# A change to a kernel

A Trainium2 kernel in Tile for eight cores. Each change is traced through the code before it is run; then its result is given, and at the end why.

## The inputs

From the reference program:

~~~python
kernel_name = 'mk_adj_resnorm_d4_adj_r2_817e0f'
~~~

The reference program's inputs, by name, type and shape, before any split over the cores:

~~~text
x: bfloat16 [2048, 256]
adj: bfloat16 [2048, 2048]
L0_gnn_W: bfloat16 [4, 64, 64]
L0_gnn_V: bfloat16 [4, 2, 64, 1]
L0_gnn_enc_bn_gamma: bfloat16 [256]
L0_gnn_enc_bn_beta: bfloat16 [256]
L0_gnn_enc_mlp_W: bfloat16 [256, 256]
L0_gnn_enc_mlp_b: bfloat16 [256]
L0_gnn_enc_mlp_bn_gamma: bfloat16 [256]
L0_gnn_enc_mlp_bn_beta: bfloat16 [256]
L0_gnn_dec_mlp_W: bfloat16 [256, 256]
L0_gnn_dec_mlp_b: bfloat16 [256]
L0_gnn_dec_mlp_bn_gamma: bfloat16 [256]
L0_gnn_dec_mlp_bn_beta: bfloat16 [256]
L1_gnn_W: bfloat16 [256, 256]
L2_gnn_Wq: bfloat16 [256, 256]
L2_gnn_bq: bfloat16 [256]
L2_gnn_Wk: bfloat16 [256, 256]
L2_gnn_bk: bfloat16 [256]
L2_gnn_Wv: bfloat16 [256, 256]
L2_gnn_bv: bfloat16 [256]
L3_gnn_W: bfloat16 [256, 256]
L3_gnn_b: bfloat16 [256]
~~~

## The kernel

This version passes the check below.

~~~python
import concourse.bass as bass
from concourse import mybir
from concourse.masks import make_identity
CORES = ("core_a", "core_b", "hbm")
AF = mybir.ActivationFunctionType
OP = mybir.AluOpType
AX = mybir.AxisListType
BF = mybir.dt.bfloat16
F32 = mybir.dt.float32
I32 = mybir.dt.int32
ET = mybir.EngineType
EPS_BN = 1e-6
EPS_LN = 1e-5
EPS_DEG = 1e-8
def input_shard_spec():
    return {"x": (CORES, None), "adj": (CORES, None)}
def kernel(tc, ins, outs):
    nc = tc.nc
    groups = [list(range(8))]
    out = outs[0]
    with tc.sbuf_pool(name="sb", bufs=1) as sb:
        def tile(shape, dt, name, tag=None, bufs=1):
            return sb.tile(shape, dt, name=name, tag=tag or name, bufs=bufs)
        recv = {}
        half = ([128, 8, 256], BF)
        for name, (shape, dt) in dict(
            f2=([128, 8, 256], BF), xw=([128, 8, 2, 4, 66], BF), st1=([128, 8, 12], F32),
            st2=([128, 8, 12], F32), h0=half, h1=half, st3=([128, 8, 12], F32), x10=half, x11=half,
            x2t0=half, x2t1=half, v=([128, 8, 2, 256], BF), x30=half, x31=half, o0=half, o1=half,
        ).items():
            recv[name] = tile(shape, dt, "g_" + name)
        names = list(recv)
        with tc.collective(replica_groups=groups, shared_outs=[t[120:128] if n == "f2" else t[:] for n, t in recv.items()], sems=len(names)) as cc:
            def gather(name, src, pattern="R p f -> S p R f", dst=None):
                sem = cc.sems[names.index(name)]
                dst = recv[name][:] if dst is None else dst
                inc = cc.remote_dma_broadcast_einops(dst, src, remote_sem=sem, repeat=pattern)
                cc.wait_inc(sem, inc, acquire=[dst])
                return recv[name]
            with tc.manual_schedule(engines={ET.PE, ET.DVE, ET.Activation}):
                body(tc, nc, sb, tile, ins, out, gather, recv)
def body(tc, nc, sb, tile, ins, out, gather, recv):
    V, S, PE, G = nc.vector, nc.scalar, nc.tensor, nc.gpsimd
    def ts(out, in0, s1, op0, s2=None, op1=None):
        if op1 is None:
            V.tensor_scalar(out=out, in0=in0, scalar1=s1, scalar2=None, op0=op0)
        else:
            V.tensor_scalar(out=out, in0=in0, scalar1=s1, scalar2=s2, op0=op0, op1=op1)
    def tt(out, a, b, op, eng=None):
        (eng or V).tensor_tensor(out=out, in0=a, in1=b, op=op)
    def stt(out, a, s, b, op0, op1):
        V.scalar_tensor_tensor(out=out, in0=a, scalar=s, in1=b, op0=op0, op1=op1)
    wl = tile([128, 2, 64], BF, "wl")
    nc.scalar.dma_start(out=wl[:], in_=ins["L0_gnn_W"][:, :, :].rearrange("(c h) d e -> (h d) c e", h=2))
    vb = tile([128, 2, 2, 64], BF, "vb")
    for hh, eng in enumerate((nc.sync, nc.scalar)):
        eng.dma_start(out=vb[hh * 64:(hh + 1) * 64].rearrange("p c k e -> p c (k e)"),
                      in_=ins["L0_gnn_V"][:, :, :, :].rearrange("(c t) k d o -> t c (k d o)", t=2)[hh:hh + 1].to_broadcast([64, 2, 128]))
    x = tile([128, 2, 256], BF, "x")
    nc.sync.dma_start(out=x[:], in_=ins["x"][:, :].rearrange("(c p) f -> p c f", p=128))
    adj = tile([128, 2, 2048], BF, "adj")
    for q in range(2):
        nc.sync.dma_start(out=adj[:, :, q * 1024:(q + 1) * 1024], in_=ins["adj"][:, q * 1024:(q + 1) * 1024].rearrange("(c p) j -> p c j", p=128))
    wnames = ["L0_gnn_enc_mlp_W", "L0_gnn_dec_mlp_W", "L1_gnn_W", "L2_gnn_Wq", "L2_gnn_Wk", "L2_gnn_Wv", "L3_gnn_W"]
    vec_names = ["L0_gnn_enc_bn_gamma", "L0_gnn_enc_bn_beta", "L0_gnn_enc_mlp_b", "L0_gnn_enc_mlp_bn_gamma",
                 "L0_gnn_enc_mlp_bn_beta", "L0_gnn_dec_mlp_b", "L0_gnn_dec_mlp_bn_gamma", "L0_gnn_dec_mlp_bn_beta",
                 "L2_gnn_bq"]
    nv = len(vec_names)
    wall = tile([128, len(wnames), 2, 256], BF, "wall")
    wload = {n: wall[:, k] for k, n in enumerate(wnames)}
    vecs = tile([16, 256], BF, "vecs")
    rows = tile([1, 2, 256], BF, "rows")
    ones = tile([128, 128], BF, "ones")
    V.memset(ones[:], 1.0)
    warm = tile([128, 2], F32, "warm")
    S.activation(warm[:], ones[:, 0:2], AF.Sigmoid)
    ident = tile([128, 128], BF, "ident")
    make_identity(nc, ident[:])
    f2g = recv["f2"]
    G.memset(f2g[0:96], 0.0)
    G.memset(f2g[96:120], 0.0)
    wv = tile([128, 2, 3, 128], BF, "wv")
    V.memset(wv[:], 0.0)
    bd = tile([128, 2, 128], BF, "bd")
    V.memset(bd[:], 0.0)
    xwo = tile([128, 2, 4, 66], BF, "xwo")
    V.memset(xwo[:, :, :, 64:66], 1.0)
    identf = tile([128, 8], F32, "identf")
    V.tensor_copy(identf[:], ident[:, 120:128])
    onecol = tile([128, 1], F32, "onecol")
    V.tensor_reduce(out=onecol[:], in_=identf[:, 4:8], axis=AX.X, op=OP.add)
    ident2 = tile([128, 128], BF, "ident2")
    ts(ident2[:], ident[:], 2.0, OP.mult)
    with tc.psum_pool(name="psA", bufs=1) as ps:
        def ptile(shape, dt, tag, bufs):
            return ps.tile(shape, dt, name=tag, tag=tag, bufs=bufs)
        def small(shape, dt):
            return ptile(shape, dt, "small", 2)
        px = small([128, 2, 2, 128], BF)
        for fc in range(2):
            for c in range(2):
                PE.transpose(px[:, fc, c, :], x[:, c, fc * 128:(fc + 1) * 128], ident[:])
        xt = tile([128, 2, 256], BF, "xt")
        S.copy(xt[:], px[:].rearrange("p a b c -> p a (b c)"))
        wvm = tile([128, 2, 2, 64], F32, "wvm")
        wvr = tile([128, 2, 2], F32, "wvr")
        tt(wvm[:], vb[:], wl[:].unsqueeze(2).to_broadcast([128, 2, 2, 64]), OP.mult)
        V.tensor_reduce(out=wvr[:], in_=wvm[:], axis=AX.X, op=OP.add)
        wvf = wv[:].rearrange("p a k b -> p (a k b)")
        for hh in range(2):
            rws = slice(hh * 64, (hh + 1) * 64)
            o = 120 + hh
            V.tensor_copy(wvf[rws, o:o + 387:386], wvr[rws, :, 1])
        for hh in range(2):
            rws = slice(hh * 64, (hh + 1) * 64)
            o = (1 + hh) * 128 + 124 + hh
            V.tensor_copy(wvf[rws, o:o + 387:386], wvr[rws, :, 0])
        p = small([128, 256], F32)
        for c in range(2):
            PE.matmul(p[:], lhsT=wv[:, c, 0, :], rhs=xt[:, c, :], start=(c == 0), stop=(c == 1))
        f2 = tile([128, 256], BF, "f2")
        ts(f2[:], p[:], onecol[:, 0:1], OP.add)
        gather("f2", f2[120:128], dst=f2g[120:128])
        f1 = tile([128, 4, 256], BF, "f1", "f1")
        for c in range(2):
            p = small([128, 2, 256], F32)
            for hh in range(2):
                PE.matmul(p[:, hh, :], lhsT=wv[:, c, 1 + hh, :], rhs=xt[:, c, :], start=True, stop=True)
            if c == 0:
                tt(f1[:, 0:2, :], p[:], identf[:, 0:2].unsqueeze(2).to_broadcast([128, 2, 256]), OP.add)
            else:
                for hh in range(2):
                    S.activation(f1[:, 2 + hh, :], p[:, hh, :], AF.Identity, bias=identf[:, 2 + hh:3 + hh])
        for hh in range(2):
            rws = slice(hh * 64, (hh + 1) * 64)
            V.tensor_copy(bd[rws, :, hh * 64:(hh + 1) * 64], wl[rws, :, :])
        p = small([128, 2, 2, 128], F32)
        for c in range(2):
            for fc in range(2):
                PE.matmul(p[:, c, fc, :], lhsT=xt[:, fc, c * 128:(c + 1) * 128], rhs=bd[:, fc, :], start=True, stop=True)
        S.copy(xwo[:, :, :, 0:64], p[:].rearrange("p c f (h d) -> p c (f h) d", d=64))
        xwg = gather("xw", xwo[:], pattern="R p c h d -> S p R c h d")
        V.memset(wall[:, :, 0, 0:1], 0.0)
        for n in wnames[:2]:
            nc.sync.dma_start(out=wload[n], in_=ins[n][:, :].rearrange("(c p) f -> p c f", p=128))
        for k, n in enumerate(vec_names):
            nc.sync.dma_start(out=vecs[k:k + 1, :], in_=ins[n][:].unsqueeze(0))
        for n in wnames[2:]:
            nc.sync.dma_start(out=wload[n], in_=ins[n][:, :].rearrange("(c p) f -> p c f", p=128))
        for k, n in enumerate(("L2_gnn_bv", "L3_gnn_b")):
            nc.sync.dma_start(out=rows[:, k, :], in_=ins[n][:].unsqueeze(0))
        adjt = tile([128, 16, 256], BF, "adjt")
        def adj_transpose(q, c, copy):
            p = small([128, 4, 128], BF)
            for k in range(4):
                jc = 4 * q + k
                PE.transpose(p[:, k, :], adj[:, c, jc * 128:(jc + 1) * 128], ident[:])
            copy(adjt[:, 4 * q:4 * q + 4, c * 128:(c + 1) * 128], p[:])
        et = [tile([128, 16, 256], BF, "et%d" % h) for h in range(4)]
        nm01 = tile([128, 16, 256], BF, "nm01")
        dg = [tile([128, 2, 128], BF, "dg%d" % h) for h in range(4)]
        nmax = tile([128, 4, 2], BF, "nmax")
        wrow = tile([128, 4, 2], BF, "wrow")
        mxs, zs = {}, {}
        def z_group(g):
            h, q = divmod(g, 4)
            z = ptile([128, 4, 256], F32, "z", 2)
            for k in range(4):
                jc = 4 * q + k
                PE.matmul(z[:, k, :], lhsT=f2g[:, jc // 2, (jc % 2) * 128:(jc % 2 + 1) * 128], rhs=f1[:, h, :], start=True, stop=True)
            S.activation(et[h][:, 4 * q:4 * q + 4, :], z[:], AF.Sigmoid)
        def prod(h, q, eng=None):
            sl = slice(4 * q, 4 * q + 4)
            tt(et[h][:, sl, :], et[h][:, sl, :], adjt[:, sl, :], OP.mult, eng)
        def tree(h, n, eng=None):
            if n == 8:
                mx = mxs[h] = tile([128, 8, 256], BF, "mx%d" % h, "mx", 2)
                tt(mx[:], et[h][:, 0:8, :], et[h][:, 8:16, :], OP.max, eng)
            else:
                mx = mxs[h]
                tt(mx[:, 0:n, :], mx[:, 0:n, :], mx[:, n:2 * n, :], OP.max, eng)
        pmx = {}
        def max_transpose(h):
            p = pmx[h] = small([128, 2, 128], BF)
            for c in range(2):
                PE.transpose(p[:, c, :], mxs[h][:, 0, c * 128:(c + 1) * 128], ident[:])
        def max_diag(h):
            nm = tile([128, 2], F32, "nm%d" % h)
            V.tensor_reduce(out=nm[:], in_=pmx[h][:], axis=AX.X, op=OP.max, negate=True)
            ts(nmax[:, h, :], nm[:], 0.0, OP.min)
            for c in range(2):
                ts(dg[h][:, c, :], ident[:], nmax[:, h, c:c + 1], OP.mult)
        mbs = {}
        def max_bcast(h):
            p = small([128, 256], F32)
            PE.matmul(p[:], lhsT=ones[:], rhs=dg[h][:].rearrange("p c i -> p (c i)"), start=True, stop=True)
            mb = mbs[h] = tile([128, 256], BF, "mb%d" % h)
            V.tensor_copy(mb[:], p[:])
        def sub(h, q):
            sl = slice(4 * q, 4 * q + 4)
            tt(et[h][:, sl, :], et[h][:, sl, :], mbs[h][:].unsqueeze(1).to_broadcast([128, 4, 256]), OP.add)
        def exp_sb(h, q):
            S.activation(et[h][:, 8 * q:8 * q + 8, :], et[h][:, 8 * q:8 * q + 8, :], AF.Exp)
        def exp_ps(h, q):
            db = dg[h][:].rearrange("p c i -> p (c i)").unsqueeze(1).to_broadcast([128, 2, 256])
            z = ptile([128, 4, 256], F32, "z", 2)
            for k in range(2):
                jc = 4 * q + 2 * k
                PE.matmul(z[:, 2 * k:2 * k + 2, :], lhsT=ident[:], rhs=et[h][:, jc:jc + 2, :], start=True, stop=False)
                PE.matmul(z[:, 2 * k:2 * k + 2, :], lhsT=ones[:], rhs=db, start=False, stop=True)
            S.activation(et[h][:, 4 * q:4 * q + 4, :], z[:], AF.Exp)
        acc, nmx = [], []
        def nonedge(c, qs):
            if 0 in qs:
                nmx.append(ptile([128, 4, 66], F32, "acc", 2))
            for jc in qs:
                PE.matmul(nmx[c][:], lhsT=nm01[:, jc, c * 128:(c + 1) * 128],
                          rhs=xwg[:, jc // 2, jc % 2, :, :].rearrange("p h d -> p (h d)"), start=(jc == 0), stop=(jc == 15))
        def att(h, c):
            if len(acc) <= c:
                acc.append(ptile([128, 4, 66], F32, "acc", 2))
            for jc in range(16):
                PE.matmul(acc[c][:, h, 0:65], lhsT=et[h][:, jc, c * 128:(c + 1) * 128],
                          rhs=xwg[:, jc // 2, jc % 2, h, 0:65], start=(jc == 0), stop=(jc == 15))
        nmxs = tile([128, 2, 4, 66], F32, "nmxs")
        araw = tile([128, 2, 4, 66], F32, "araw")
        def correct(h):
            for c in range(2):
                stt(araw[:, c, h, 0:65], nmxs[:, c, h, 0:65], wrow[:, h, c:c + 1], acc[c][:, h, 0:65], OP.mult, OP.subtract)
        r = tile([128, 2, 4], F32, "r")
        flag = tile([128, 2], F32, "flag")
        xa = tile([128, 2, 4, 64], BF, "xa")
        def finish(h0, h1):
            ts(r[:, :, h0:h1], araw[:, :, h0:h1, 64], -0.5, OP.min)
            V.reciprocal(r[:, :, h0:h1], r[:, :, h0:h1])
            for c in range(2):
                tt(xa[:, c, h0:h1], araw[:, c, h0:h1, 0:64], r[:, c, h0:h1].unsqueeze(2).to_broadcast([128, h1 - h0, 64]), OP.mult)
        def edge_only(h, q, eng=None):
            sl = slice(4 * q, 4 * q + 4)
            tt(et[h][:, sl, :], et[h][:, sl, :], nm01[:, sl, :], OP.mult, eng)
        adj_transpose(0, 0, V.tensor_copy)
        adj_transpose(0, 1, V.tensor_copy)
        z_group(0)
        z_group(1)
        for q in range(1, 4):
            for c in range(2):
                adj_transpose(q, c, V.tensor_copy)
            z_group(q + 1)
        for q in range(4):
            prod(0, q)
        ts(nm01[:], adjt[:], 0.0, OP.is_equal)
        for g in range(5, 10):
            z_group(g)
        tree(0, 8)
        prod(1, 0)
        tree(0, 4)
        tree(0, 2)
        prod(1, 1)
        tree(0, 1)
        for q in range(4):
            nonedge(0, range(4 * q, 4 * q + 4))
            z_group(10 + q)
        max_transpose(0)
        max_diag(0)
        prod(1, 2)
        prod(1, 3)
        z_group(14)
        max_bcast(0)
        z_group(15)
        tree(1, 8)
        for q in range(4):
            prod(2, q, G)
        sub(0, 0)
        tree(1, 4)
        sub(0, 1)
        tree(1, 2)
        V.tensor_copy(nmxs[:, 0], nmx[0][:])
        tree(1, 1)
        nonedge(1, range(0, 16))
        max_transpose(1)
        max_diag(1)
        sub(0, 2)
        sub(0, 3)
        V.tensor_copy(nmxs[:, 1], nmx[1][:])
        for q in range(2):
            exp_sb(0, q)
        exp_ps(1, 0)
        exp_ps(1, 1)
        prod(3, 2, G)
        prod(3, 3, G)
        prod(3, 0)
        prod(3, 1)
        tree(3, 8)
        tree(3, 4)
        tree(3, 2)
        tree(3, 1)
        for c in range(2):
            att(0, c)
        exp_ps(1, 2)
        exp_ps(1, 3)
        max_transpose(3)
        max_diag(3)
        tree(2, 8)
        tree(2, 4)
        tree(2, 2)
        tree(2, 1)
        S.activation(wrow[:, 0:2, :], nmax[:, 0:2, :], AF.Exp)
        exp_ps(3, 0)
        exp_ps(3, 1)
        for c in range(2):
            att(1, c)
        exp_ps(3, 2)
        exp_ps(3, 3)
        max_transpose(2)
        max_diag(2)
        max_bcast(2)
        for q in range(4):
            sub(2, q)
        ts(nm01[:], nm01[:], 0.0, OP.is_equal)
        S.activation(wrow[:, 2:4, :], nmax[:, 2:4, :], AF.Exp)
        for q in range(2):
            exp_sb(2, q)
        for q in range(4):
            edge_only(0, q, G)
        correct(0)
        correct(1)
        finish(0, 2)
        for c in range(2):
            att(3, c)
        pd = small([128, 2], F32)
        for c in range(2):
            for jc in range(16):
                PE.matmul(pd[:, c:c + 1], lhsT=adjt[:, jc, c * 128:(c + 1) * 128], rhs=ones[:, 0:1], start=(jc == 0), stop=(jc == 15))
        dd = tile([128, 4], F32, "dd")
        ts(dd[:, 0:2], pd[:], 1.0, OP.add)
        ts(dd[:, 2:4], pd[:], EPS_DEG, OP.add)
        for c in range(2):
            att(2, c)
        correct(3)
        correct(2)
        finish(2, 4)
    with tc.psum_pool(name="psB", bufs=1, reuse_waits="tile") as ps:
        def small(shape, dt):
            return ps.tile(shape, dt, name="small", tag="small", bufs=4)
        def big(shape, dt):
            return ps.tile(shape, dt, name="big", tag="big", bufs=2)
        def wtile(shape, dt):
            return ps.tile(shape, dt, name="wt", tag="wt", bufs=1)
        hp = ps.tile([128, 512], F32, name="heat", tag="heat", bufs=1)
        def heat(n, gate=None):
            if gate is not None:
                PE.matmul(hp[0:1, 0:8], lhsT=gate.bitcast(BF)[:, 1:2], rhs=adj[:, 0, 0:8], start=True, stop=True)
            for k in range(n):
                PE.matmul(hp[:], lhsT=ident[:], rhs=adj[:, k % 2, 0:512], start=True, stop=True)
        def transposed(n):
            wt = tile([128, 2, 256], BF, "t_" + n)
            p = wtile([128, 2, 2, 128], BF)
            for a in range(2):
                for b in range(2):
                    PE.transpose(p[:, b, a, :], wload[n][:, a, b * 128:(b + 1) * 128], ident[:])
            S.copy(wt[:], p[:].rearrange("p a b c -> p a (b c)"))
            return wt
        def to_cols(src):
            res = []
            for fc in range(2):
                p = small([128, 2, 128], BF)
                for c in range(2):
                    PE.transpose(p[:, c, :], src[:, c, fc * 128:(fc + 1) * 128], ident[:])
                res.append(p[:].rearrange("p a b -> p (a b)"))
            return res
        def rsqrt_steps(out, var, eps, fold, name):
            n = out.shape[1]
            t = tile([128, 6, n], F32, name + "_rs")
            v, y, f, u, q = (t[:, k, :] for k in range(5))
            return [
                lambda: ts(v, var, eps, OP.add) if isinstance(eps, float) else tt(v, var, eps, OP.add),
                lambda: ts(y.bitcast(I32), v.bitcast(I32), -0.5, OP.mult, float(0x5F1FFFF9), OP.add),
                lambda: tt(u, y, y, OP.mult),
                lambda: ts(f, y, -0.6941095198745708, OP.mult) if fold is None else stt(f, y, -0.6941095198745708, fold, OP.mult, OP.mult),
                lambda: tt(u, u, v, OP.mult),
                lambda: stt(q, u, -3.346113, u, OP.add, OP.mult),
                lambda: stt(q, q, 4.440480, u, OP.add, OP.mult),
                lambda: stt(out, q, -3.533617, f, OP.add, OP.mult),
            ]
        def rsqrt(out, var, eps, fold, name):
            for step in rsqrt_steps(out, var, eps, fold, name):
                step()
        p = wtile([128, 2, 16], BF)
        for c in range(2):
            PE.transpose(p[:, c, 0:nv], vecs[0:nv, c * 128:(c + 1) * 128], ident[0:nv, 0:nv])
        vt = tile([128, 2, 16], F32, "vt")
        S.copy(vt[:, :, 0:nv], p[:, :, 0:nv])
        def vec(n):
            return vt[:, :, vec_names.index(n)]
        def bn_send(tag, srcs):
            st = tile([128, 2, 6], F32, "st_" + tag)
            for c in range(2):
                V.bn_stats(st[:, c, :], srcs[c])
            return gather(tag, st[:].rearrange("p a b -> p (a b)"))
        def bn_coef(tag, g, gamma, beta):
            mv = tile([128, 2, 2], F32, "mv_" + tag)
            sc = tile([128, 2], F32, "s_" + tag)
            nmean = tile([128, 2], F32, "nmean_" + tag)
            gv = g[:].rearrange("p r (c k) -> p c r k", c=2)
            for c in range(2):
                V.bn_aggr(mv[:, c, :], gv[:, c])
            heat(4, mv[:, 1, 1:2])
            steps = rsqrt_steps(sc[:], mv[:, :, 1], EPS_BN, vec(gamma), "bn_" + tag)
            for step in steps[:2]:
                step()
            ts(nmean[:], mv[:, :, 0], -1.0, OP.mult)
            for step in steps[2:]:
                step()
            t = tile([128, 2], F32, "t_" + tag)
            for c in range(2):
                stt(t[:, c:c + 1], nmean[:, c:c + 1], sc[:, c:c + 1], vec(beta)[:, c:c + 1], OP.mult, OP.add)
            return [sc[:, c:c + 1] for c in range(2)], [t[:, c:c + 1] for c in range(2)]
        def affine(dst, src, s, t):
            ts(dst[:, 0, :], src[0], s[0], OP.mult, t[0], OP.add)
            S.activation(dst[:, 1, :], src[1], AF.Identity, bias=t[1], scale=s[1])
        def linear_t(w, src, add=None):
            res = []
            for ec in range(2):
                p = small([128, 256], F32)
                if add is not None:
                    PE.matmul(p[:], lhsT=ident[:], rhs=add[:, ec, :], start=True, stop=False)
                for k in range(2):
                    PE.matmul(p[:], lhsT=w[:, k, ec * 128:(ec + 1) * 128], rhs=src[:, k, :], start=(add is None and k == 0), stop=(k == 1))
                res.append(p)
            return res
        def elu(dst, u, full, b, name):
            m = tile([128, 2, 256], F32, name + "_m", "elu_m", 1)
            e = tile([128, 2, 256], F32, name + "_e", "elu_e", 1)
            d = tile([128, 2, 256], F32, name + "_d", "elu_d", 1)
            if b is None:
                ts(m[:, 0], u[0][:], 0.0, OP.min)
                S.activation(m[:, 1], u[1][:], AF.Relu, scale=-1.0)
                bm = [-1.0, -1.0]
            else:
                ts(m[:, 0], u[0][:], b[0][:, 0:1], OP.add, 0.0, OP.min)
                S.activation(m[:, 1], u[1][:], AF.Relu, bias=b[2][:, 1:2], scale=-1.0)
                bm = [b[1][:, c:c + 1] for c in range(2)]
            heat(3, m[:, 0, 0:1])
            S.activation(e[:, 0], m[:, 0], AF.Exp)
            S.activation(e[:, 1], m[:, 1], AF.Exp, scale=-1.0)
            stt(d[:, 0], full[0][:], bm[0], m[:, 0], OP.add, OP.subtract)
            stt(d[:, 1], full[1][:], bm[1], m[:, 1], OP.add, OP.add)
            for c in range(2):
                tt(dst[:, c], d[:, c], e[:, c], OP.add)
        def bias_cols(n):
            t = tile([128, 2, 2], F32, "b_" + n)
            ts(t[:, 0, :], vec(n), -1.0, OP.add)
            ts(t[:, 1, :], vec(n), -1.0, OP.mult)
            return vec(n), t[:, 0, :], t[:, 1, :]
        xct = to_cols(xa[:].rearrange("p c h d -> p c (h d)"))
        g1 = bn_send("st1", xct)
        wenct = transposed("L0_gnn_enc_mlp_W")
        wdect = transposed("L0_gnn_dec_mlp_W")
        wqt = transposed("L2_gnn_Wq")
        wkt = transposed("L2_gnn_Wk")
        heat(2)
        for q in range(4):
            edge_only(2, q, G)
        ddi = tile([128, 4], F32, "ddi")
        steps = rsqrt_steps(ddi[:], dd[:], 0.0, None, "deg")
        for k in range(2):
            edge_only(1, k)
            for step in steps[4 * k:4 * k + 4]:
                step()
        s1, t1 = bn_coef("st1", g1, "L0_gnn_enc_bn_gamma", "L0_gnn_enc_bn_beta")
        xnt = tile([128, 2, 256], BF, "xnt")
        affine(xnt, xct, s1, t1)
        benc = bias_cols("L0_gnn_enc_mlp_b")
        bdec = bias_cols("L0_gnn_dec_mlp_b")
        u = linear_t(wenct, xnt)
        full = linear_t(wenct, xnt, xnt)
        for q in range(2, 4):
            edge_only(1, q)
        ht = tile([128, 2, 256], BF, "ht")
        elu(ht, u, full, benc, "elu1")
        hr = tile([128, 2, 256], BF, "hr")
        hg = []
        for c in range(2):
            p = small([128, 2, 128], BF)
            for fc in range(2):
                PE.transpose(p[:, fc, :], ht[:, fc, c * 128:(c + 1) * 128], ident[:])
            (V.tensor_copy if c else S.copy)(hr[:, c, :], p[:].rearrange("p a b -> p (a b)"))
            hg.append(gather("h%d" % c, hr[:, c, :]))
            if c == 0:
                g2 = bn_send("st2", [ht[:, c, :] for c in range(2)])
        for q in range(4):
            edge_only(3, q)
        w3t = transposed("L3_gnn_W")
        heat(3)
        p = wtile([128, 2, 128], BF)
        for c in range(2):
            PE.transpose(p[:, c, :], bd[:, c, :], ident[:])
        bdt = tile([128, 2, 128], BF, "bdt")
        S.copy(bdt[:], p[:])
        ts(flag[:], araw[:, :, 0, 64], -0.5, OP.is_lt)
        rp = tile([128, 2, 4], F32, "rp")
        stt(rp[:], r[:], -1.0, flag[:].unsqueeze(2).to_broadcast([128, 2, 4]), OP.mult, OP.mult)
        dfl = tile([128, 2, 128], BF, "dfl")
        for c in range(2):
            ts(dfl[:, c, :], ident[:], flag[:, c:c + 1], OP.mult)
        pf = wtile([128, 256], F32)
        PE.matmul(pf[:], lhsT=ones[:], rhs=dfl[:].rearrange("p c i -> p (c i)"), start=True, stop=True)
        s2, t2 = bn_coef("st2", g2, "L0_gnn_enc_mlp_bn_gamma", "L0_gnn_enc_mlp_bn_beta")
        t2f = tile([128, 2, 256], F32, "t2f", "f1")
        for c in range(2):
            ts(t2f[:, c, :], pf[:], t2[c], OP.mult)
        di = [ddi[:, k:k + 1] for k in range(4)]
        dsq = tile([128, 4], F32, "dsq")
        tt(dsq[:], dd[:], ddi[:], OP.mult)
        edd = tile([128, 4], F32, "edd")
        ts(edd[:], dd[:], EPS_LN, OP.mult)
        yr = tile([128, 2, 4, 64], BF, "yr")
        ac = [big([128, 4, 64], F32) for c in range(2)]
        for cj in range(2):
            for c in range(2):
                for h in range(4):
                    for rk in range(8):
                        PE.matmul(ac[c][:, h, :], lhsT=et[h][:, 2 * rk + cj, c * 128:(c + 1) * 128],
                                  rhs=hg[cj][:, rk, h * 64:(h + 1) * 64], start=(cj == 0 and rk == 0 and h == 0), stop=(cj == 1 and rk == 7),
                                  skip_group_check=True)
        for c in range(2):
            tt(yr[:, c], ac[c][:], rp[:, c, :].unsqueeze(2).to_broadcast([128, 4, 64]), OP.mult)
        p = to_cols(yr[:].rearrange("p c h d -> p c (h d)"))
        yt = tile([128, 2, 256], BF, "yt")
        u = []
        for c in range(2):
            stt(yt[:, c, :], p[c], s2[c], t2f[:, c, :], OP.mult, OP.add)
            u.append(small([128, 256], F32))
            PE.matmul(u[c][:], lhsT=bdt[:, c, :], rhs=yt[:, c, :], start=True, stop=True)
        yct = tile([128, 2, 256], BF, "yct")
        elu(yct, u, u, None, "elu2")
        u = linear_t(wdect, yct)
        full = linear_t(wdect, yct, yct)
        gt = tile([128, 2, 256], F32, "gt")
        elu(gt, u, full, bdec, "elu3")
        g3 = bn_send("st3", [gt[:, c, :] for c in range(2)])
        heat(3)
        s3, t3 = bn_coef("st3", g3, "L0_gnn_dec_mlp_bn_gamma", "L0_gnn_dec_mlp_bn_beta")
        zt = tile([128, 2, 256], BF, "zt")
        affine(zt, [gt[:, c, :] for c in range(2)], s3, t3)
        pre = []
        for c in range(2):
            p = big([128, 256], F32)
            PE.matmul(p[:], lhsT=ident[:], rhs=x[:, c, :], start=True, stop=False, skip_group_check=True)
            pre.append(p)
        for fc in range(2):
            for c in range(2):
                PE.matmul(pre[c][:, fc * 128:(fc + 1) * 128], lhsT=zt[:, fc, c * 128:(c + 1) * 128], rhs=ident[:],
                          start=False, stop=(fc == 1), skip_group_check=True)
        def ln_stats(pre, eps, fold, name, heat=heat):
            mv = tile([128, 2, 2], F32, name + "_mv")
            st = tile([128, 2, 6], F32, name + "_st")
            y = tile([128, 2], F32, name + "_y")
            for c in range(2):
                V.bn_stats(st[:, c, :], pre[c])
            for c in range(2):
                V.bn_aggr(mv[:, c, :], st[:, c, :])
            if name in ("ln1", "ln2", "ln3"):
                heat(4, mv[:, 1, 1:2])
            rsqrt(y[:], mv[:, :, 1], eps, fold, name)
            return [mv[:, c, 0:1] for c in range(2)], y
        def normalize(dst, pre, m, y):
            ts(dst, pre, m, OP.subtract, y, OP.mult)
        m, y = ln_stats([p[:] for p in pre], EPS_LN, ddi[:, 0:2], "ln1")
        x1s = tile([128, 2, 256], BF, "x1s")
        x1g = []
        for c in range(2):
            normalize(x1s[:, c, :], pre[c][:], m[c], y[:, c:c + 1])
            x1g.append(gather("x1%d" % c, x1s[:, c, :]))
        x1q = tile([128, 2, 256], F32, "x1q")
        yq = tile([128, 2], F32, "ln1_yq")
        tt(yq[:], y[:], dd[:, 0:2], OP.mult)
        for c in range(2):
            normalize(x1q[:, c, :], pre[c][:], m[c], yq[:, c:c + 1])
        p = wtile([128, 2, 256], F32)
        for dc in range(2):
            for ec in range(2):
                PE.matmul(p[:, dc, :], lhsT=wqt[:, ec, dc * 128:(dc + 1) * 128], rhs=wkt[:, ec, :], start=(ec == 0), stop=(ec == 1))
        mqk = tile([128, 2, 256], BF, "mqk")
        S.mul(mqk[:], p[:], 1.0 / 16.0)
        bqb = tile([128, 2], BF, "bqb")
        S.copy(bqb[:], vec("L2_gnn_bq"))
        p = wtile([128, 2], F32)
        for kc in range(2):
            for ec in range(2):
                PE.matmul(p[:, kc:kc + 1], lhsT=wkt[:, ec, kc * 128:(kc + 1) * 128], rhs=bqb[:, ec:ec + 1], start=(ec == 0), stop=(ec == 1))
        gb = tile([128, 2], F32, "gb")
        S.mul(gb[:], p[:], 1.0 / 16.0)
        p = wtile([128, 256], F32)
        PE.matmul(p[:], lhsT=ones[0:1, :], rhs=rows[:, 1, :], start=True, stop=True)
        b3b = tile([128, 256], F32, "b3b")
        S.copy(b3b[:], p[:])
        heat(3)
        def adj_times(g, own, name):
            p = [big([128, 256], F32) for fc in range(2)]
            if own is not None:
                for c in range(2):
                    for fc in range(2):
                        PE.matmul(p[fc][:, c * 128:(c + 1) * 128], lhsT=own[:, c, fc * 128:(fc + 1) * 128], rhs=ident[:],
                                  start=(c == 0), stop=False, skip_group_check=True)
            for c in range(2):
                for fc in range(2):
                    for rk in range(8):
                        PE.matmul(p[fc][:], lhsT=g[c][:, rk, fc * 128:(fc + 1) * 128], rhs=adjt[:, 2 * rk + c, :],
                                  start=(own is None and c == 0 and rk == 0), stop=(c == 1 and rk == 7), skip_group_check=True)
            yt = tile([128, 2, 256], BF, name)
            V.tensor_copy(yt[:, 0, :], p[0][:])
            S.copy(yt[:, 1, :], p[1][:])
            return yt
        def linear_r(src, w, add=()):
            ps_ = [small([128, 256], F32) for c in range(2)]
            for c in range(2):
                for k, a in enumerate(add):
                    PE.matmul(ps_[c][:], lhsT=ident[:], rhs=a[:, c, :], start=(k == 0), stop=False)
            for fc in range(2):
                for c in range(2):
                    PE.matmul(ps_[c][:], lhsT=src[:, fc, c * 128:(c + 1) * 128], rhs=w[:, fc, :], start=(fc == 0 and not add), stop=(fc == 1))
            return ps_
        y1t = adj_times(x1g, x1s, "y1t")
        p = linear_r(y1t, wload["L1_gnn_W"])
        pre = tile([128, 2, 256], F32, "pre2")
        for c in range(2):
            stt(pre[:, c, :], p[c][:], 0.0, x1q[:, c, :], OP.max, OP.add)
        m, y = ln_stats([pre[:, c, :] for c in range(2)], edd[:, 0:2], None, "ln2")
        x2b = tile([128, 2, 256], BF, "x2b")
        x2t = tile([128, 2, 2, 128], BF, "x2t")
        x2tg = []
        for c in range(2):
            normalize(x2b[:, c, :], pre[:, c, :], m[c], y[:, c:c + 1])
            p = small([128, 2, 128], BF)
            for fc in range(2):
                PE.transpose(p[:, fc, :], x2b[:, c, fc * 128:(fc + 1) * 128], ident[:])
            (V.tensor_copy if c else S.copy)(x2t[:, c], p[:])
            x2tg.append(gather("x2t%d" % c, x2t[:, c].rearrange("p a b -> p (a b)")))
        x2 = tile([128, 2, 256], F32, "x2", "gt")
        p = small([128, 2, 256], F32)
        for kc in range(2):
            for c in range(2):
                for k in range(2):
                    PE.matmul(p[:, kc, c * 128:(c + 1) * 128], lhsT=mqk[:, k, kc * 128:(kc + 1) * 128], rhs=x2t[:, c, k, :], start=(k == 0), stop=(k == 1))
        gtt = tile([128, 2, 256], BF, "gtt")
        for c in range(2):
            ts(gtt[:, c, :], p[:, c, :], gb[:, c:c + 1], OP.add)
        p = small([128, 2, 256], F32)
        for c in range(2):
            for fc in range(2):
                PE.matmul(p[:, c, :], lhsT=x2t[:, c, fc, :], rhs=wload["L2_gnn_Wv"][:, fc, :], start=(fc == 0), stop=False)
            PE.matmul(p[:, c, :], lhsT=ones[0:1, :], rhs=rows[:, 0, :], start=False, stop=True)
        vo = tile([128, 2, 256], BF, "vo")
        S.copy(vo[:], p[:])
        vg = gather("v", vo[:], pattern="R p c f -> S p R c f")
        for c in range(2):
            normalize(x2[:, c, :], pre[:, c, :], m[c], y[:, c:c + 1])
    with tc.psum_pool(name="psC", bufs=1, reuse_waits="tile") as ps:
        pt = tile([128, 16, 2, 128], BF, "pt")
        rs = tile([128, 2], F32, "rs")
        pre = tile([128, 2, 256], F32, "pre3", "x1q")
        sps, nms = {}, {}
        prs = [tile([128, 2048], BF, "pr%d" % c, "mx", 2) for c in range(2)]
        rqs = [tile([128, 4], F32, "rq%d" % c) for c in range(2)]
        mqs = [tile([128, 4], F32, "mq%d" % c) for c in range(2)]
        def score(c, q):
            cj, r4 = divmod(q, 2)
            p = sps[c, q] = ps.tile([128, 512], F32, name="s", tag="s", bufs=5)
            av = adj[:, c, :].rearrange("p (r j i) -> p r j i", j=2, i=128)[:, 4 * r4:4 * r4 + 4, cj, :]
            PE.matmul(p[:], lhsT=ident2[:], rhs=av, start=True, stop=False)
            for kc in range(2):
                kv = x2tg[cj][:].rearrange("p r (k i) -> p r k i", k=2)[:, 4 * r4:4 * r4 + 4, kc, :]
                PE.matmul(p[:], lhsT=gtt[:, kc, c * 128:(c + 1) * 128], rhs=kv, start=False, stop=(kc == 1))
            V.tensor_reduce(out=mqs[c][:, q:q + 1], in_=p[:], axis=AX.X, op=OP.max)
        def row_max(c):
            nms[c] = tile([128, 1], F32, "l2nm%d" % c)
            V.tensor_reduce(out=nms[c][:], in_=mqs[c][:], axis=AX.X, op=OP.max, negate=True)
        tps = {}
        def soft(c, q):
            S.activation(prs[c][:, q * 512:(q + 1) * 512], sps[c, q][:], AF.Exp, bias=nms[c][:, 0:1], accum_out=rqs[c][:, q:q + 1])
        def flip(c, q):
            p = ps.tile([128, 4, 128], BF, name="tp", tag="tp", bufs=2)
            for k in range(4):
                PE.transpose(p[:, k, :], prs[c][:, (4 * q + k) * 128:(4 * q + k + 1) * 128], ident[:])
            V.tensor_copy(pt[:, 4 * q:4 * q + 4, c, :], p[:])
        def attend(c):
            V.tensor_reduce(out=rs[:, c:c + 1], in_=rqs[c][:], axis=AX.X, op=OP.add)
            V.reciprocal(rs[:, c:c + 1], rs[:, c:c + 1])
            p = ps.tile([128, 256], F32, name="o", tag="o", bufs=1)
            for k in range(16):
                cj, rk = divmod(k, 8)
                PE.matmul(p[:], lhsT=pt[:, k, c, :], rhs=vg[:, rk, cj, :], start=(k == 0), stop=(k == 15))
            stt(pre[:, c, :], p[:], rs[:, c:c + 1], x2[:, c, :], OP.mult, OP.add)
        for q in range(4):
            score(0, q)
        row_max(0)
        score(1, 0)
        for q in range(4):
            soft(0, q)
            if q:
                score(1, q)
            flip(0, q)
        row_max(1)
        attend(0)
        for q in range(4):
            soft(1, q)
            flip(1, q)
        attend(1)
    with tc.psum_pool(name="psD", bufs=1, reuse_waits="tile") as ps:
        def small(shape, dt):
            return ps.tile(shape, dt, name="small", tag="small", bufs=3)
        def big(shape, dt):
            return ps.tile(shape, dt, name="big", tag="big", bufs=2)
        hp = ps.tile([128, 512], F32, name="heat", tag="heat", bufs=1)
        def heat(n, gate=None):
            if gate is not None:
                PE.matmul(hp[0:1, 0:8], lhsT=gate.bitcast(BF)[:, 1:2], rhs=adj[:, 0, 0:8], start=True, stop=True)
            for k in range(n):
                PE.matmul(hp[:], lhsT=ident[:], rhs=adj[:, k % 2, 0:512], start=True, stop=True)
        m, y = ln_stats([pre[:, c, :] for c in range(2)], EPS_LN, ddi[:, 2:4], "ln3", heat)
        x3s = tile([128, 2, 256], BF, "x3s")
        x3g = []
        for c in range(2):
            normalize(x3s[:, c, :], pre[:, c, :], m[c], y[:, c:c + 1])
            x3g.append(gather("x3%d" % c, x3s[:, c, :]))
        x3q = tile([128, 2, 256], F32, "x3q", "pre2")
        x3h = tile([128, 2, 256], BF, "x3h")
        x3l = tile([128, 2, 256], BF, "x3l")
        yq = tile([128, 2], F32, "ln3_yq")
        tt(yq[:], y[:], dd[:, 2:4], OP.mult)
        for c in range(2):
            normalize(x3q[:, c, :], pre[:, c, :], m[c], yq[:, c:c + 1])
            stt(x3q[:, c, :], b3b[:], dsq[:, 2 + c:3 + c], x3q[:, c, :], OP.mult, OP.add)
            V.tensor_copy(x3h[:, c, :], x3q[:, c, :])
            tt(x3l[:, c, :], x3q[:, c, :], x3h[:, c, :], OP.subtract)
        heat(4, x3q[:, 0, 0:1])
        y3t = adj_times(x3g, None, "y3t")
        p = linear_r(y3t, w3t, (x3h, x3l))
        m, y = ln_stats([p[c][:] for c in range(2)], edd[:, 2:4], None, "ln4")
        x4 = tile([128, 2, 256], BF, "x4")
        ov = out[:, :].rearrange("(r c p) f -> p c r f", p=128, c=2)
        for c in range(2):
            normalize(x4[:, c, :], p[c][:], m[c], y[:, c:c + 1])
            og = gather("o%d" % c, x4[:, c, :])
            nc.sync.dma_start(out=ov[:, c], in_=og[:])
~~~

## The check

Each version is built for the chip and then run in the instruction-level simulator with its race detector on. The run must end, and the outputs must be finite and agree with the reference within bounds. A version can fail by a data race, a semaphore race, a deadlock, NaN or inf, wrong values, a read of memory that it has not written, or a refusal by the build. The simulator fills memory that was never written with NaN and refuses most reads of bytes that still belong to an earlier tile. Tile gives a tile its slot at its first write; tiles of one tag take their slots in the order in which the code first writes them, while other ready work may be reordered; a deadlock over slots is found when the kernel is built.

## Change 1, to the kernel above

~~~diff
--- before.py
+++ after.py
@@ -72,6 +72,8 @@
     rows = tile([1, 2, 256], BF, "rows")
     ones = tile([128, 128], BF, "ones")
     V.memset(ones[:], 1.0)
+    wv = tile([128, 2, 3, 128], BF, "wv")
+    V.memset(wv[:], 0.0)
     warm = tile([128, 2], F32, "warm")
     S.activation(warm[:], ones[:, 0:2], AF.Sigmoid)
     ident = tile([128, 128], BF, "ident")
@@ -79,8 +81,6 @@
     f2g = recv["f2"]
     G.memset(f2g[0:96], 0.0)
     G.memset(f2g[96:120], 0.0)
-    wv = tile([128, 2, 3, 128], BF, "wv")
-    V.memset(wv[:], 0.0)
     bd = tile([128, 2, 128], BF, "bd")
     V.memset(bd[:], 0.0)
     xwo = tile([128, 2, 4, 66], BF, "xwo")
@@ -96,12 +96,18 @@
             return ps.tile(shape, dt, name=tag, tag=tag, bufs=bufs)
         def small(shape, dt):
             return ptile(shape, dt, "small", 2)
+        hz = ptile([128, 4, 256], F32, "z", 2)
+        def preheat(n):
+            for k in range(n):
+                PE.matmul(hz[:, 0:2, :], lhsT=ones[:], rhs=ones[:].unsqueeze(1).to_broadcast([128, 4, 128]), start=True, stop=True)
+        preheat(6)
         px = small([128, 2, 2, 128], BF)
         for fc in range(2):
             for c in range(2):
                 PE.transpose(px[:, fc, c, :], x[:, c, fc * 128:(fc + 1) * 128], ident[:])
         xt = tile([128, 2, 256], BF, "xt")
         S.copy(xt[:], px[:].rearrange("p a b c -> p a (b c)"))
+        preheat(2)
         wvm = tile([128, 2, 2, 64], F32, "wvm")
         wvr = tile([128, 2, 2], F32, "wvr")
         tt(wvm[:], vb[:], wl[:].unsqueeze(2).to_broadcast([128, 2, 2, 64]), OP.mult)
@@ -187,15 +193,17 @@
         def max_diag(h):
             nm = tile([128, 2], F32, "nm%d" % h)
             V.tensor_reduce(out=nm[:], in_=pmx[h][:], axis=AX.X, op=OP.max, negate=True)
+            for c in range(2):
+                ts(dg[h][:, c, :], ident[:], nm[:, c:c + 1], OP.mult, 0.0, OP.min)
             ts(nmax[:, h, :], nm[:], 0.0, OP.min)
-            for c in range(2):
-                ts(dg[h][:, c, :], ident[:], nmax[:, h, c:c + 1], OP.mult)
         mbs = {}
-        def max_bcast(h):
-            p = small([128, 256], F32)
-            PE.matmul(p[:], lhsT=ones[:], rhs=dg[h][:].rearrange("p c i -> p (c i)"), start=True, stop=True)
-            mb = mbs[h] = tile([128, 256], BF, "mb%d" % h)
-            V.tensor_copy(mb[:], p[:])
+        def max_bcast_mm(h):
+            mbs[h] = small([128, 256], F32)
+            PE.matmul(mbs[h][:], lhsT=ones[:], rhs=dg[h][:].rearrange("p c i -> p (c i)"), start=True, stop=True)
+        def max_bcast_copy(h):
+            mb = tile([128, 256], BF, "mb%d" % h)
+            V.tensor_copy(mb[:], mbs[h][:])
+            mbs[h] = mb
         def sub(h, q):
             sl = slice(4 * q, 4 * q + 4)
             tt(et[h][:, sl, :], et[h][:, sl, :], mbs[h][:].unsqueeze(1).to_broadcast([128, 4, 256]), OP.add)
@@ -216,12 +224,14 @@
             for jc in qs:
                 PE.matmul(nmx[c][:], lhsT=nm01[:, jc, c * 128:(c + 1) * 128],
                           rhs=xwg[:, jc // 2, jc % 2, :, :].rearrange("p h d -> p (h d)"), start=(jc == 0), stop=(jc == 15))
-        def att(h, c):
-            if len(acc) <= c:
-                acc.append(ptile([128, 4, 66], F32, "acc", 2))
-            for jc in range(16):
-                PE.matmul(acc[c][:, h, 0:65], lhsT=et[h][:, jc, c * 128:(c + 1) * 128],
-                          rhs=xwg[:, jc // 2, jc % 2, h, 0:65], start=(jc == 0), stop=(jc == 15))
+        def att(h, qs=range(4)):
+            for q in qs:
+                for c in range(2):
+                    if len(acc) <= c:
+                        acc.append(ptile([128, 4, 66], F32, "acc", 2))
+                    for jc in range(4 * q, 4 * q + 4):
+                        PE.matmul(acc[c][:, h, 0:65], lhsT=et[h][:, jc, c * 128:(c + 1) * 128],
+                                  rhs=xwg[:, jc // 2, jc % 2, h, 0:65], start=(jc == 0), stop=(jc == 15))
         nmxs = tile([128, 2, 4, 66], F32, "nmxs")
         araw = tile([128, 2, 4, 66], F32, "araw")
         def correct(h):
@@ -238,95 +248,76 @@
         def edge_only(h, q, eng=None):
             sl = slice(4 * q, 4 * q + 4)
             tt(et[h][:, sl, :], et[h][:, sl, :], nm01[:, sl, :], OP.mult, eng)
-        adj_transpose(0, 0, V.tensor_copy)
-        adj_transpose(0, 1, V.tensor_copy)
         z_group(0)
         z_group(1)
+        for q in range(4):
+            for c in range(2):
+                adj_transpose(q, c, V.tensor_copy)
+            if q % 2:
+                z_group(2 + q // 2)
+        prod(0, 0, G)
         for q in range(1, 4):
-            for c in range(2):
-                adj_transpose(q, c, V.tensor_copy)
-            z_group(q + 1)
-        for q in range(4):
             prod(0, q)
         ts(nm01[:], adjt[:], 0.0, OP.is_equal)
-        for g in range(5, 10):
+        for q in range(2):
+            prod(1, q, G)
+        for g in range(4, 10):
             z_group(g)
         tree(0, 8)
-        prod(1, 0)
+        prod(1, 2)
         tree(0, 4)
         tree(0, 2)
-        prod(1, 1)
+        prod(1, 3)
         tree(0, 1)
-        for q in range(4):
-            nonedge(0, range(4 * q, 4 * q + 4))
-            z_group(10 + q)
+        nonedge(0, range(0, 4))
+        z_group(10)
         max_transpose(0)
         max_diag(0)
-        prod(1, 2)
-        prod(1, 3)
-        z_group(14)
-        max_bcast(0)
-        z_group(15)
+        nonedge(0, range(4, 8))
+        z_group(11)
+        nonedge(0, range(8, 12))
+        z_group(12)
+        max_bcast_mm(0)
         tree(1, 8)
+        max_bcast_copy(0)
         for q in range(4):
             prod(2, q, G)
+        for q in range(3):
+            prod(3, q, G)
+        nonedge(0, range(12, 16))
+        z_group(13)
         sub(0, 0)
         tree(1, 4)
         sub(0, 1)
         tree(1, 2)
         V.tensor_copy(nmxs[:, 0], nmx[0][:])
         tree(1, 1)
-        nonedge(1, range(0, 16))
+        z_group(14)
         max_transpose(1)
         max_diag(1)
+        z_group(15)
         sub(0, 2)
         sub(0, 3)
+        nonedge(1, range(0, 16))
         V.tensor_copy(nmxs[:, 1], nmx[1][:])
         for q in range(2):
             exp_sb(0, q)
         exp_ps(1, 0)
         exp_ps(1, 1)
-        prod(3, 2, G)
-        prod(3, 3, G)
-        prod(3, 0)
-        prod(3, 1)
-        tree(3, 8)
-        tree(3, 4)
-        tree(3, 2)
-        tree(3, 1)
-        for c in range(2):
-            att(0, c)
+        tree(2, 8)
+        tree(2, 4)
+        prod(3, 3)
+        tree(2, 2)
+        tree(2, 1)
+        max_transpose(2)
+        max_diag(2)
+        att(0)
+        max_bcast_mm(2)
+        max_bcast_copy(2)
         exp_ps(1, 2)
         exp_ps(1, 3)
-        max_transpose(3)
-        max_diag(3)
-        tree(2, 8)
-        tree(2, 4)
-        tree(2, 2)
-        tree(2, 1)
-        S.activation(wrow[:, 0:2, :], nmax[:, 0:2, :], AF.Exp)
-        exp_ps(3, 0)
-        exp_ps(3, 1)
-        for c in range(2):
-            att(1, c)
-        exp_ps(3, 2)
-        exp_ps(3, 3)
-        max_transpose(2)
-        max_diag(2)
-        max_bcast(2)
         for q in range(4):
             sub(2, q)
-        ts(nm01[:], nm01[:], 0.0, OP.is_equal)
-        S.activation(wrow[:, 2:4, :], nmax[:, 2:4, :], AF.Exp)
-        for q in range(2):
-            exp_sb(2, q)
-        for q in range(4):
-            edge_only(0, q, G)
-        correct(0)
-        correct(1)
-        finish(0, 2)
-        for c in range(2):
-            att(3, c)
         pd = small([128, 2], F32)
         for c in range(2):
             for jc in range(16):
@@ -334,10 +325,33 @@
         dd = tile([128, 4], F32, "dd")
         ts(dd[:, 0:2], pd[:], 1.0, OP.add)
         ts(dd[:, 2:4], pd[:], EPS_DEG, OP.add)
-        for c in range(2):
-            att(2, c)
+        S.activation(wrow[:, 0:2, :], nmax[:, 0:2, :], AF.Exp)
+        for q in range(2):
+            exp_sb(2, q)
+        tree(3, 8)
+        tree(3, 4)
+        ts(nm01[:], nm01[:], 0.0, OP.is_equal)
+        tree(3, 2)
+        tree(3, 1)
+        att(1)
+        max_transpose(3)
+        max_diag(3)
+        exp_ps(3, 0)
+        exp_ps(3, 1)
+        for q in range(4):
+            edge_only(0, q, G)
+        S.activation(wrow[:, 2:4, :], nmax[:, 2:4, :], AF.Exp)
+        correct(0)
+        correct(1)
+        finish(0, 2)
+        exp_ps(3, 2)
+        exp_ps(3, 3)
+        for q in range(4):
+            edge_only(2, q, G)
+        att(2)
+        correct(2)
+        att(3)
         correct(3)
-        correct(2)
         finish(2, 4)
     with tc.psum_pool(name="psB", bufs=1, reuse_waits="tile") as ps:
         def small(shape, dt):
@@ -354,7 +368,7 @@
                 PE.matmul(hp[:], lhsT=ident[:], rhs=adj[:, k % 2, 0:512], start=True, stop=True)
         def transposed(n):
             wt = tile([128, 2, 256], BF, "t_" + n)
-            p = wtile([128, 2, 2, 128], BF)
+            p = big([128, 2, 2, 128], BF)
             for a in range(2):
                 for b in range(2):
                     PE.transpose(p[:, b, a, :], wload[n][:, a, b * 128:(b + 1) * 128], ident[:])
@@ -404,7 +418,6 @@
             gv = g[:].rearrange("p r (c k) -> p c r k", c=2)
             for c in range(2):
                 V.bn_aggr(mv[:, c, :], gv[:, c])
-            heat(4, mv[:, 1, 1:2])
             steps = rsqrt_steps(sc[:], mv[:, :, 1], EPS_BN, vec(gamma), "bn_" + tag)
             for step in steps[:2]:
                 step()
@@ -440,7 +453,7 @@
                 ts(m[:, 0], u[0][:], b[0][:, 0:1], OP.add, 0.0, OP.min)
                 S.activation(m[:, 1], u[1][:], AF.Relu, bias=b[2][:, 1:2], scale=-1.0)
                 bm = [b[1][:, c:c + 1] for c in range(2)]
-            heat(3, m[:, 0, 0:1])
+            heat(4)
             S.activation(e[:, 0], m[:, 0], AF.Exp)
             S.activation(e[:, 1], m[:, 1], AF.Exp, scale=-1.0)
             stt(d[:, 0], full[0][:], bm[0], m[:, 0], OP.add, OP.subtract)
@@ -455,18 +468,19 @@
         xct = to_cols(xa[:].rearrange("p c h d -> p c (h d)"))
         g1 = bn_send("st1", xct)
         wenct = transposed("L0_gnn_enc_mlp_W")
+        heat(1)
         wdect = transposed("L0_gnn_dec_mlp_W")
+        heat(1)
         wqt = transposed("L2_gnn_Wq")
+        heat(1)
         wkt = transposed("L2_gnn_Wk")
-        heat(2)
-        for q in range(4):
-            edge_only(2, q, G)
+        heat(1)
         ddi = tile([128, 4], F32, "ddi")
         steps = rsqrt_steps(ddi[:], dd[:], 0.0, None, "deg")
-        for k in range(2):
-            edge_only(1, k)
-            for step in steps[4 * k:4 * k + 4]:
-                step()
+        for k in range(8):
+            steps[k]()
+            if k == 1:
+                edge_only(1, 0)
         s1, t1 = bn_coef("st1", g1, "L0_gnn_enc_bn_gamma", "L0_gnn_enc_bn_beta")
         xnt = tile([128, 2, 256], BF, "xnt")
         affine(xnt, xct, s1, t1)
@@ -474,7 +488,7 @@
         bdec = bias_cols("L0_gnn_dec_mlp_b")
         u = linear_t(wenct, xnt)
         full = linear_t(wenct, xnt, xnt)
-        for q in range(2, 4):
+        for q in range(1, 3):
             edge_only(1, q)
         ht = tile([128, 2, 256], BF, "ht")
         elu(ht, u, full, benc, "elu1")
@@ -488,6 +502,7 @@
             hg.append(gather("h%d" % c, hr[:, c, :]))
             if c == 0:
                 g2 = bn_send("st2", [ht[:, c, :] for c in range(2)])
+        edge_only(1, 3)
         for q in range(4):
             edge_only(3, q)
         w3t = transposed("L3_gnn_W")
@@ -539,7 +554,7 @@
         gt = tile([128, 2, 256], F32, "gt")
         elu(gt, u, full, bdec, "elu3")
         g3 = bn_send("st3", [gt[:, c, :] for c in range(2)])
-        heat(3)
+        heat(8)
         s3, t3 = bn_coef("st3", g3, "L0_gnn_dec_mlp_bn_gamma", "L0_gnn_dec_mlp_bn_beta")
         zt = tile([128, 2, 256], BF, "zt")
         affine(zt, [gt[:, c, :] for c in range(2)], s3, t3)
@@ -560,8 +575,7 @@
                 V.bn_stats(st[:, c, :], pre[c])
             for c in range(2):
                 V.bn_aggr(mv[:, c, :], st[:, c, :])
-            if name in ("ln1", "ln2", "ln3"):
-                heat(4, mv[:, 1, 1:2])
+            heat(dict(ln1=5, ln2=6, ln3=10, ln4=0)[name])
             rsqrt(y[:], mv[:, :, 1], eps, fold, name)
             return [mv[:, c, 0:1] for c in range(2)], y
         def normalize(dst, pre, m, y):
@@ -734,7 +748,6 @@
             stt(x3q[:, c, :], b3b[:], dsq[:, 2 + c:3 + c], x3q[:, c, :], OP.mult, OP.add)
             V.tensor_copy(x3h[:, c, :], x3q[:, c, :])
             tt(x3l[:, c, :], x3q[:, c, :], x3h[:, c, :], OP.subtract)
-        heat(4, x3q[:, 0, 0:1])
         y3t = adj_times(x3g, None, "y3t")
         p = linear_r(y3t, w3t, (x3h, x3l))
         m, y = ln_stats([p[c][:] for c in range(2)], edd[:, 2:4], None, "ln4")
~~~

### Trace

1. The diff in order.
- `wv` and its memset move up. `hz` (tag `z`, 2 slots) and `preheat` are new.
- `max_diag` builds `dg` from `nm`; `max_bcast` splits in two.
- `att` loops quarters outside, `c` inside.
- The main sequence of `z_group`, `prod`, `tree`, `sub`, `exp`, `att`, `edge_only` is reordered, and more `prod`/`edge_only` calls go to `G`.
- `transposed` uses tag `big`; heat counts change and gates go; `edge_only(1, ..)` is redistributed; `edge_only(2, ..)` moves into psA.

2. `wv`: the memset still precedes the `wvf` copies, on the same engine and in the same code order. Closed.

3. `preheat`: `hz[:, 0:2, :]` is 2 x 256 fp32, which is 2048 bytes, one bank. The moving operand `[128, 4, 128]` has 512 columns, so the counts agree. `ones` is written by `V.memset` beforehand. Is slot space short? Tag `z` is 2 banks x 2, `small` 2, `acc` 2, so 8 banks, unchanged. `hz` takes the first `z` slot, `z_group(0)` the second, and `z_group(1)` waits for the last preheat, issued earlier on TensorE. No cycle.

4. `max_diag`: `ident * nm`, then `min 0.0`. Off the diagonal 0 stays 0; on it min(nm, 0) results, rounded to bf16 as before. The fp32 scalar `nm[:, c:c + 1]` is a legal [P, 1] operand. Value preserved.

5. The broadcast split: `mbs[0]` holds a `small` slot from `max_bcast_mm(0)` to `max_bcast_copy(0)`; only `tree(1, 8)` lies between. `sub(0, 0)` comes after the copy replaces `mbs[0]` with the SBUF tile. For h = 2 the calls are adjacent. Closed.

6. `att`: for each q, c = 0 then c = 1, jc 4q to 4q+3. First trip jc 0 has start, last jc 15 has stop. The two open groups lie in `acc[0]` and `acc[1]`, two tiles in separate banks. The Trainium skill's PSUM page says a first matmul clears bits over its own bank and quadrants, so neither group disturbs the other, and head h finishes before the next head starts. The `acc` slots come free after the two copies into `nmxs`, which precede `att(0)`. Closed.

7. The main sequence, traced by which `z_group` has written `et` before each `prod`. `h, q = divmod(g, 4)`, and `S.activation(et[h][:, 4 * q:4 * q + 4, :], z[:], AF.Sigmoid)` is the only initial writer of `et[h]`.
- `z_group(0)`, `z_group(1)`: et[0] quarters 0 and 1.
- The q loop: q = 1 gives `z_group(2)`, q = 3 gives `z_group(3)`: et[0] quarters 2 and 3.
- `prod(0, 0, G)` and `prod(0, 1..3)`: all four quarters are written, and `adjt` is full. Fine.
- Next, `for q in range(2): prod(1, q, G)`, ahead of `for g in range(4, 10): z_group(g)`.

8. Has anything written et[1] at that `prod(1, 0, G)`? Groups 0 to 3 all have h = 0. Group 4 = (1, 0) and group 5 = (1, 1) come in the following loop. The instruction is `tt(et[h][:, sl, :], et[h][:, sl, :], adjt[:, sl, :], OP.mult, eng)`: it reads `et[1][:, 0:4, :]` and writes it back. The tile is declared as `et = [tile([128, 16, 256], BF, "et%d" % h) ...]` with its own tag and no memset, so no earlier content exists under that name.

9. Could scheduling place the Sigmoid first? Dependencies follow the traced order: the `prod` is traced first, so the later activation on the same bytes is a write after read and must wait for it. Pool lies outside `manual_schedule`, but that frees ready work only; it cannot turn a traced write-after-read into read-after-write. The read meets memory never written, on every schedule. Afterwards `z_group(4)` overwrites the product with plain sigmoids, so the adjacency mask on quarters 0 and 1 of head 1 would also be lost, as `prod(1, 2)` and `prod(1, 3)` cover only the others.

10. The same test on head 2 and head 3. `prod(2, q, G)` comes after `z_group(11)`: groups 8 to 11 are written. Fine. `for q in range(3): prod(3, q, G)` comes after `z_group(12)` = (3, 0), but before `z_group(13)` = (3, 1) and `z_group(14)` = (3, 2). Quarters 1 and 2 of et[3] are therefore read unwritten as well. `prod(3, 3)` follows `z_group(15)`; fine.

11. `edge_only(2, q, G)` against `att(2)`. With w = exp(-max), N the nonedge sum and E the edge sum, `att` delivers E + wN, and `correct` computes `wrow * nmxs - acc` = -E. Here the four `edge_only(2, q, G)` calls, with `nm01` already inverted, precede `att(2)`, so acc = E and araw = wN - E. Wherever nonedges exist, head 2 is wrong. This is a value fault, later than step 8. `edge_only(0)` follows `att(0)`, and `edge_only(1, 0)`, then `range(1, 3)`, then 3, all follow `att(1)`; those hold.

12. The `mx` tag, 2 slots: heads now go 0, 1, 2, 3. `tree(2, 8)` needs mx0, read last by `max_transpose(0)`, earlier; `tree(3, 8)` needs mx1, released by `max_transpose(1)`, earlier. No deadlock.

13. psB: `transposed` puts 1 KiB into `big`; banks remain small 4, big 2, wt 1, heat 1 = 8. Each tile is evacuated by `S.copy` before `ac` needs the slots. `ln_stats` for ln4 calls the psB `heat` with 0, and the loop is empty with no gate, so nothing is emitted into the closed pool. Removed gates carried only matmuls into `hp`, never read.

14. Ranking: the `prod(1, 0, G)` read of et[1] is met first and is certain on any schedule. The et[3] reads come next, then lost masks and the head 2 correction as wrong values. Any NaN produced there descends from that unwritten read, which is the earlier event. The forecast is a failure by reading memory never written.

Verdict before the run: it reads memory that it has not written, or goes out of bounds (chance of passing: 3 in 100).

### Result

The version read memory that it had not written, or went out of bounds.

~~~text
concourse.bass_interp.WorkerFailure: Worker process crashed during simulation: 1 (exit code 1), 2 (exit code 1), 3 (exit code 1), 4 (exit code 1), 5 (exit code 1), 6 (exit code 1), 7 (exit code 1), 8 (exit code 1)
Worker 1 raised RuntimeError: Attempt to read data for sbuf tensor et1_229 (id: 45) accessed memory that's uninitialized
(The other workers' errors are in this exception's `raised`, and on stderr.)
~~~

## Trying a fix

Step 8 found it: the message names `et1_229`, the tile of `et[1]` that `prod(1, q, G)` reads before `z_group(4)` and `z_group(5)`. Step 10 finds the same slip on head 3. A repair must put sigmoids before products, and `att(2)` before the masks of step 11.

~~~diff
--- before.py
+++ after.py
@@ -260,8 +260,8 @@
             prod(0, q)
         ts(nm01[:], adjt[:], 0.0, OP.is_equal)
+        for g in range(4, 10):
+            z_group(g)
         for q in range(2):
             prod(1, q, G)
-        for g in range(4, 10):
-            z_group(g)
         tree(0, 8)
         prod(1, 2)
@@ -283,6 +283,4 @@
         for q in range(4):
             prod(2, q, G)
-        for q in range(3):
-            prod(3, q, G)
         nonedge(0, range(12, 16))
         z_group(13)
@@ -294,4 +292,6 @@
         tree(1, 1)
         z_group(14)
+        for q in range(3):
+            prod(3, q, G)
         max_transpose(1)
         max_diag(1)
@@ -347,7 +347,7 @@
         exp_ps(3, 2)
         exp_ps(3, 3)
+        att(2)
         for q in range(4):
             edge_only(2, q, G)
-        att(2)
         correct(2)
         att(3)
~~~

Groups 4 and 5 now precede the Pool products of head 1, and groups 12 to 14 precede those of head 3. `att(2)` reads the unmasked exponentials that `correct(2)` expects. No tile or slot is added, and every moved product still precedes its tree. The risk left is a fault hidden by the early stop, in the reordered PSUM use or the changed heat calls; none shows in the code. Chance of passing: 88 in 100.

The patched version passed the check.

The pass confirms that the patched order removes the unwritten read, and the patch cures the fault; the patched version was not run on a chip. It does not prove the head 3 hunks or the `att(2)` swap, which no run tested alone. It gives up the early trace places of `prod(1, q, G)` and `prod(3, q, G)`. `prod(3, 0, G)` needs only `z_group(12)` and could have stayed where it was.

## Why change 1 failed

The rule comes from the check: each byte that a product reads needs an earlier write, and an in-place product reads its own output slice. In the starting kernel `prod(1, 0)` stood after `for g in range(5, 10)`, with group 4 earlier still, in the `z_group(q + 1)` loop.

A chip would be harmed: the Sigmoid overwrites the product, so those quarters keep unmasked scores (code; not run).

The trace in hindsight. The cause was reached correctly. Steps 8 and 9 decided it, and both hold.

Two wordings are loose: in step 9, `z_group(4)` overwrites quarter 0 only and `z_group(5)` overwrites quarter 1; in step 1, only the `prod` calls on `G` grow in number, while the `edge_only` calls on `G` stay at eight.

Two points rest on the code, as no run tested either alone. Step 10's reads of quarters 1 and 2 of `et[3]` are absent from the patched version, where the products follow `z_group(14)`. Step 11's value fault in head 2 is also absent there, since `att(2)` comes first.

To carry over. When in-place products, or the groups that write their tiles, are moved in the trace, map each product's (head, quarter) to the group index that first writes it, and check that this group is called before it; check likewise that a mask applied in place comes after the sum that expects unmasked entries.
